# A change to a kernel

A Trainium2 kernel in raw Bass. Each change is traced through the code before it is run; then its result is given, and at the end why.

## The inputs

The reference program's inputs, by name, type and shape:

~~~text
x: float32 [8, 1024, 64]
adj: int32 [1024, 1024]
L0_gnn_W: float32 [64, 64]
L0_gnn_a: float32 [128, 1]
L1_gnn_W_self: float32 [64, 64]
L1_gnn_b_self: float32 [64]
L1_gnn_W_neigh: float32 [64, 64]
L1_gnn_b_neigh: float32 [64]
L1_gnn_ln_gamma: float32 [64]
L1_gnn_ln_beta: float32 [64]
L2_gnn_w0: float32 [1, 1]
L2_gnn_b0: float32 [1]
L2_gnn_wa: float32 [64]
L2_gnn_ba: float32 [64]
L3_gnn_W: float32 [64, 64]
L3_gnn_a: float32 [128, 1]
~~~

## The kernel

This version passes the check below.

~~~python
from contextlib import ExitStack
import concourse.bass as bass
from concourse import mybir
ALU = mybir.AluOpType
ACT = mybir.ActivationFunctionType
F32 = mybir.dt.float32
BF16 = mybir.dt.bfloat16
I32 = mybir.dt.int32
AX_X = mybir.AxisListType.X
P = 128
ATT0, MEAN, CHAN, ATT3 = range(4)
LAYERS = 4
EPS = 1e-5
SLOPE = 0.2
BIG = float(2.0 ** 100)
BIG_E = float(2.0 ** 80)
def build(nc, x_in, adj_in, w_in, out):
    B, N, D = x_in.shape
    T = N // P
    G = D + 2
    V = D + 1
    VQ = 2 * V
    CH = T // 2
    SPLIT = 2
    NR = 6
    with ExitStack() as ctx:
        def sb(name, shape, dt=F32):
            return ctx.enter_context(nc.sbuf_tensor(name, shape, dt))
        def ps(name, shape):
            return ctx.enter_context(nc.psum_tensor(name, shape, F32))
        def sem(name):
            return ctx.enter_context(nc.semaphore(name))
        x = sb("x", [P, B, T, D])
        maskT = sb("maskT", [P, T, N], BF16)
        nmaskT = sb("nmaskT", [P, T, N], BF16)
        deg = sb("deg", [P, T])
        deg1 = sb("deg1", [P, T])
        rdeg = sb("rdeg", [P, T])
        lone = sb("lone", [P, T])
        some = sb("some", [P, T])
        base = sb("base", [P, T, D])
        ones = sb("ones", [P, P])
        ident = sb("ident", [P, P])
        identb = sb("identb", [P, P], BF16)
        onesb = sb("onesb", [P, 1], BF16)
        avg = sb("avg", [P, 1])
        mhalf = sb("mhalf", [P, T])
        mone = sb("mone", [P, 1])
        rows = sb("rows", [1, NR * D + 2])
        par_rows = sb("par_rows", [P, NR * D + 2])
        k0 = sb("k0", [P, 1])
        b0 = sb("b0", [P, 1])
        wnat = [sb(f"wnat{g}", [D, D]) for g in range(2)]
        wtr = [sb(f"wtr{g}", [D, D]) for g in range(2)]
        acol = [sb(f"acol{g}", [D, 2]) for g in range(2)]
        arep = [sb(f"arep{g}", [D, P]) for g in range(2)]
        wext = [sb(f"wext{g}", [P, 2 * G]) for g in range(2)]
        wconv = sb("wconv", [P, 4 * D])
        wstack = [sb(f"wstack{g}", [P, D]) for g in range(2)]
        w1rep = [sb(f"w1rep{g}", [P, P]) for g in range(2)]
        lnsum = sb("lnsum", [P, T])
        cent = sb("cent", [P, T, D])
        sq = sb("sq", [P, T, D])
        var = sb("var", [P, T])
        vare = sb("vare", [P, T])
        rstd = sb("rstd", [P, T])
        h = sb("h", [P, 2, T, D])
        hT = sb("hT", [P, T // 2, P])
        hp = sb("hp", [P, 2, T, G + 2])
        s1bc = sb("s1bc", [P, N])
        hc = sb("hc", [P, 2, T, 2 * D])
        ab = sb("ab", [P, T, D])
        rl = sb("rl", [P, T, D])
        sp = sb("sp", [P, T, D])
        feat = sb("feat", [P, 2, T, D])
        sc = sb("sc", [P, 2, T, D])
        selfp = sb("selfp", [P, 2, T, D])
        smx = sb("smx", [P, P])
        mcol = sb("mcol", [D, 1])
        diag = sb("diag", [D, 2 * D])
        hsum = sb("hsum", [P, 2])
        hm = sb("hm", [P, 2, D])
        s2big = sb("s2big", [P, 2, T])
        z08 = sb("z08", [P, T])
        pre = sb("pre", [P, 4, T])
        ex = sb("ex", [P, 2, 4, T])
        vq = sb("vq", [P, 2, T])
        ee = sb("ee", [P, T, D])
        reach = sb("reach", [P, T, N], BF16)
        C = sb("C", [P, 2, T, N], BF16)
        miss = sb("miss", [P, 2, SPLIT, N], BF16)
        adj = C[:].rearrange("p a t n -> p (a t n)").bitcast(I32).rearrange("p (t n) -> p t n", t=T)
        mask = nmaskT
        top = sb("top", [P, 2, T, VQ])
        rest = sb("rest", [P, 2, T, VQ])
        low = sb("low", [P, 2, T, VQ], BF16)
        num = sb("num", [P, 2, T, VQ])
        den = sb("den", [P, T])
        rden = sb("rden", [P, T, D])
        att = sb("att", [P, T, D])
        em1 = sb("em1", [P, T, D])
        en = sb("en", [P, T, D])
        so = sb("so", [P, T, D])
        conv = sb("conv", [P, T, D])
        sr = sb("sr", [P, T, D])
        osum = sb("osum", [P, T])
        ovar = sb("ovar", [P, T])
        ovare = sb("ovare", [P, T])
        orstd = sb("orstd", [P, T])
        oc, osq = em1, en
        acc = ps("acc", [P, CH, 512])
        tp = ps("tp", [P, 2, 512])
        pj = ps("pj", [P, 2, 512])
        MEANS = P
        MAXIMA = P + D
        DEG = 2 * VQ
        def mask_bank(t):
            return acc[:, t % CH].bitcast(BF16).rearrange("p (j i) -> p j i", i=P)
        names = """x_in0 x_in1 x_in2 w_in row_in const_g ident_g identb_g rows_ps rows_sb wt_ps wt_sb arep_sb wa_ps wa_sb
            mask_nat mask_tr maskT_dve maskT_act acc_free nmask_dve nmask_act deg_ps deg_sb deg1_sb base_sb base2_sb scal_sb
            ln_sum ln_cent ln_sq ln_ss ln_var ln_rstd h_done tr_done hT_done pj_done s1_done hp_done s1bc_done hc_done
            ab_done e1_done ln1_done rl_done feat_done sc1_done sc_done
            self_done smx_done mxt_done mcol_done diag_done mbc_done hm_done s2big_done z08_done pre_done ex_done
            vq_done reach_done c_done miss_done scm_done ee_done chE_done topcopy_done top_done rest_done low_done main_done
            diff_done den_done rden_done att_done filled_done pos_done en_done em1_done
            conv_done conv_relu_done osum_done ocent_done osq_done oss_done ovar_done orstd_done
            onorm_done ogamma_done obeta_done x_done out_done""".split() + [f"adj_in{k}" for k in range(T // 2)]
        S = {n: sem(n) for n in names}
        def item(l, b):
            return B * l + b + 1
        def att_item(l, b):
            return B * (l // 3) + b + 1
        def avg_item(l, b):
            return B * (0, 0, 1, 2)[l] + b + 1
        def tr_item(l, b):
            return B * (0, 1, 1, 2)[l] + b + 1
        def freed(l, b, c):
            return CH * (item(l, b) - 1) + c
        def upper(t):
            return t.bitcast(BF16).rearrange("p t (v two) -> p t v two", two=2)[:, :, :, 1]
        def spread(t, d):
            return t.unsqueeze(2).to_broadcast([P, t.shape[1], d])
        def along(r):
            return r.unsqueeze(1).to_broadcast([P, T, r.shape[1]])
        width = (VQ, D, 2 * D, VQ)
        ATT = (ATT0, ATT3)
        def very_first(it):
            return isinstance(it[1], int) and it == (0, 0)
        def par_row(n):
            return par_rows[:, n * D:(n + 1) * D]
        B_SELF, B_NEIGH, GAMMA, BETA, WA, BA = range(NR)
        def walk(step):
            def walk_layer(l, fori):
                nxt = (lambda b: (l + 1, b)) if l + 1 < LAYERS else (lambda b: None)
                step((l, 2), (l, 1), (l, 0), (l - 1, B - 1) if l else None, 0)
                step((l, 3), (l, 2), (l, 1), (l, 0), 1)
                with fori(2, B - 3, 2) as b:
                    step((l, b + 2), (l, b + 1), (l, b), (l, b - 1), 0)
                    step((l, b + 3), (l, b + 2), (l, b + 1), (l, b), 1)
                step(nxt(0), (l, B - 1), (l, B - 2), (l, B - 3), 0)
                step(nxt(1), nxt(0), (l, B - 1), (l, B - 2), 1)
            return walk_layer
        def run(eng, step):
            walk_layer = walk(step)
            for l in range(LAYERS):
                walk_layer(l, eng.Fori)
            step(None, None, None, (LAYERS - 1, B - 1), 0)
        block = ctx.enter_context(nc.Block())
        @block.sync
        def _(sync):
            xv = x_in.rearrange("b (p t) d -> p b (t d)", t=T)
            xs = x[:].rearrange("p b t d -> p b (t d)")
            sync.dma_start(xs[:, 0:1], xv[:, 0:1]).then_inc(S["x_in0"], 16)
            for g, (w, a) in enumerate(((w_in["L0_gnn_W"], w_in["L0_gnn_a"]), (w_in["L3_gnn_W"], w_in["L3_gnn_a"]))):
                sync.dma_start(wnat[g][:], w).then_inc(S["w_in"], 16)
                for c in range(2):
                    sync.dma_start(acol[g][:, c:c + 1], a[c * D:(c + 1) * D, :]).then_inc(S["w_in"], 16)
            sync.dma_start(xs[:, 1:2], xv[:, 1:2]).then_inc(S["x_in1"], 16)
            for n, name in enumerate(("L1_gnn_b_self", "L1_gnn_b_neigh", "L1_gnn_ln_gamma", "L1_gnn_ln_beta",
                                      "L2_gnn_wa", "L2_gnn_ba")):
                sync.dma_start(rows[0:1, n * D:(n + 1) * D], w_in[name].rearrange("(o d) -> o d", o=1)).then_inc(S["row_in"], 16)
            sync.dma_start(rows[0:1, NR * D:NR * D + 1], w_in["L2_gnn_w0"]).then_inc(S["row_in"], 16)
            sync.dma_start(rows[0:1, NR * D + 1:NR * D + 2],
                           w_in["L2_gnn_b0"].rearrange("(o d) -> o d", o=1)).then_inc(S["row_in"], 16)
            sync.wait_ge(S["const_g"], 1)
            for half in range(2):
                q, o = slice(half * D, half * D + D), half * 2 * D
                sync.dma_start(wconv[q, o:o + D], w_in["L1_gnn_W_self"]).then_inc(S["row_in"], 16)
                sync.dma_start(wconv[q, o + D:o + 2 * D], w_in["L1_gnn_W_neigh"]).then_inc(S["row_in"], 16)
            sync.dma_start(xs[:, 2:B], xv[:, 2:B]).then_inc(S["x_in2"], 16)
            ov = out.rearrange("b (p t) d -> p b (t d)", t=T)
            for b in range(B):
                sync.wait_ge(S["x_done"], item(ATT3, b))
                sync.dma_start(ov[:, b:b + 1], xs[:, b:b + 1]).then_inc(S["out_done"], 16)
            sync.wait_ge(S["out_done"], 16 * B)
        W_IN, ROW_IN = 16 * 6, 16 * 12
        @block.gpsimd
        def _(pool):
            g = nc.gpsimd
            g.memset(ones[:], 1.0)
            g.memset(onesb[:], 1.0)
            g.memset(avg[:], 1.0 / N)
            g.memset(mhalf[:], -0.5)
            g.memset(mone[:], -1.0)
            g.memset(smx[:], 0.0)
            g.memset(wext[0][:], 0.0)
            g.memset(wext[1][:], 0.0)
            g.memset(wconv[:], 0.0)
            g.memset(hp[:, :, :, G:G + 1], 1.0)
            g.memset(ident[:], 0.0).then_inc(S["const_g"], 1)
            pool.wait_ge(S["const_g"], 1)
            g.affine_select(out=ident[:], in_=ident[:], compare_op=ALU.not_equal, fill=1.0, base=0,
                            pattern=[[-1, P]], channel_multiplier=1).then_inc(S["ident_g"], 1)
            pool.wait_ge(S["ident_g"], 1)
            g.tensor_copy(identb[:], ident[:]).then_inc(S["identb_g"], 1)
            def rstd_A(a):
                if not a:
                    return
                pool.wait_ge(S["ln_var"], item(*a))
                g.tensor_tensor(rstd[:], vare[:], mhalf[:], ALU.pow).then_inc(S["ln_rstd"], 1)
            def rstd_F(f):
                if not f or f[0] != MEAN:
                    return
                pool.wait_ge(S["ovar_done"], f[1] + 1)
                g.tensor_tensor(orstd[:], ovare[:], mhalf[:], ALU.pow).then_inc(S["orstd_done"], 1)
            def step(a, b, m, f, half):
                rstd_A(a)
                rstd_F(f)
            rstd_A((0, 0))
            rstd_A((0, 1))
            run(pool, step)
        @block.vector
        def _(dve):
            v = nc.vector
            def sum_A(a):
                if not a:
                    return
                l, b = a
                if l == 0:
                    dve.wait_ge(S[f"x_in{b}" if isinstance(b, int) and b < 2 else "x_in2"], 16)
                else:
                    dve.wait_ge(S["x_done"], item(l - 1, b))
                v.tensor_reduce(lnsum[:], x[:, b], AX_X, ALU.add).then_inc(S["ln_sum"], 1)
            def cent_A(a):
                if not a:
                    return
                dve.wait_ge(S["ln_sum"], item(*a))
                v.scalar_tensor_tensor(out=cent[:], in0=spread(lnsum[:], D), scalar=-1.0 / D, in1=x[:, a[1]],
                                       op0=ALU.mult, op1=ALU.add).then_inc(S["ln_cent"], 1)
            def var_A(a):
                if not a:
                    return
                dve.wait_ge(S["ln_sq"], item(*a))
                v.tensor_reduce(var[:], sq[:], AX_X, ALU.add).then_inc(S["ln_ss"], 1)
                dve.wait_ge(S["ln_ss"], item(*a))
                v.tensor_scalar(vare[:], var[:], EPS, None, ALU.add).then_inc(S["ln_var"], 1)
            def h_A(a, par):
                if not a:
                    return
                dve.wait_ge(S["ln_rstd"], item(*a))
                v.scalar_tensor_tensor(out=h[:, par], in0=cent[:], scalar=0.0, in1=spread(rstd[:], D),
                                       op0=ALU.max, op1=ALU.mult).then_inc(S["h_done"], 1)
            def feat_A(a, par):
                if not a or a[0] != CHAN:
                    return
                n = a[1] + 1
                dve.wait_ge(S["ln1_done"], n)
                v.tensor_tensor(feat[:, par], rl[:], sp[:], ALU.add).then_inc(S["feat_done"], 1)
                dve.wait_ge(S["feat_done"], n)
                v.tensor_tensor(sc[:, par], feat[:, par], along(par_row(WA)), ALU.mult).then_inc(S["sc1_done"], 1)
                dve.wait_ge(S["sc1_done"], n)
                v.tensor_tensor(sc[:, par], sc[:, par], along(par_row(BA)), ALU.add).then_inc(S["sc_done"], 1)
            def max_B(b, par):
                if not b or b[0] == MEAN:
                    return
                if b[0] in ATT:
                    s2 = hp[:, par, :, 1]
                    dve.wait_ge(S["hp_done"], att_item(*b))
                    v.tensor_scalar(s2big[:, par], s2, BIG, None, ALU.mult).then_inc(S["s2big_done"], 1)
                    v.tensor_reduce(smx[:, 0:1], s2, AX_X, ALU.max).then_inc(S["smx_done"], 1)
                else:
                    dve.wait_ge(S["sc_done"], b[1] + 1)
                    v.tensor_reduce(smx[:, 0:D], sc[:, par].rearrange("p t d -> p d t"), AX_X, ALU.max)\
                        .then_inc(S["smx_done"], 1)
            def diag_B(b):
                if not b or b[0] == MEAN:
                    return
                r = D if b[0] == CHAN else 1
                n = avg_item(*b)
                dve.wait_ge(S["mxt_done"], n)
                v.tensor_reduce(mcol[0:r], pj[0:r, 1, 0:P], AX_X, ALU.max).then_inc(S["mcol_done"], 1)
                if b[0] == CHAN:
                    v.tensor_scalar(diag[:, 0:D], ident[0:D, 0:D], pj[0:D, 0, 0:1], None, ALU.mult)
                    dve.wait_ge(S["mcol_done"], n)
                    v.tensor_scalar(diag[:, D:2 * D], ident[0:D, 0:D], mcol[:], None, ALU.mult).then_inc(S["diag_done"], 1)
            def shift_B(b, par):
                if not b or b[0] == MEAN:
                    return
                dve.wait_ge(S["mbc_done"], avg_item(*b))
                if b[0] in ATT:
                    s1, s2 = hp[:, par, :, 0], hp[:, par, :, 1]
                    top_s = pj[:, 1, MAXIMA:MAXIMA + 1]
                    v.tensor_scalar(z08[:], s1, top_s, 1.0 - SLOPE, ALU.add, ALU.mult).then_inc(S["z08_done"], 1)
                    v.tensor_scalar(pre[:, 0], s2, top_s, 0.5, ALU.subtract, ALU.mult)
                    v.tensor_scalar(pre[:, 1], s2, top_s, SLOPE, ALU.subtract, ALU.mult)
                    dve.wait_ge(S["z08_done"], att_item(*b))
                    v.tensor_scalar(pre[:, 2], z08[:], 0.0, None, ALU.min)
                    v.tensor_scalar(pre[:, 3], z08[:], -1.0, 0.0, ALU.mult, ALU.min).then_inc(S["pre_done"], 1)
                else:
                    v.tensor_tensor(sc[:, par], sc[:, par], along(pj[:, 1, MAXIMA:MAXIMA + D]), ALU.subtract)\
                        .then_inc(S["scm_done"], 1)
            def hm_B(b, f, par):
                if not b or b[0] == MEAN:
                    return
                if f and f[0] != MEAN:
                    dve.wait_ge(S["filled_done"], avg_item(*f))
                scale = 1.0 / N if b[0] in ATT else 1.0
                v.tensor_scalar(hm[:, par], pj[:, 1, MEANS:MEANS + D], scale, None, ALU.mult).then_inc(S["hm_done"], 1)
            def cmp_B(b, par, j0, j1):
                if not b or b[0] not in ATT:
                    return
                for j in range(j0, j1):
                    dve.wait_ge(S["reach_done"], T * (att_item(*b) - 1) + j + 1)
                    v.tensor_tensor(C[:, par, j], reach[:, j], maskT[:, j], ALU.min).then_inc(S["c_done"], 1)
            def miss_B(b, par, j):
                if not b or b[0] not in ATT:
                    return
                dve.wait_ge(S["c_done"], T * (att_item(*b) - 1) + j + 1)
                v.tensor_tensor(miss[:, par, j], C[:, par, j], nmaskT[:, j], ALU.add).then_inc(S["miss_done"], 1)
            def self_B(b, f, par):
                if not b or b[0] != MEAN:
                    return
                dve.wait_ge(S["hc_done"], b[1] + 1)
                if f and f[0] == MEAN:
                    dve.wait_ge(S["conv_done"], f[1] + 1)
                v.tensor_tensor(selfp[:, par], hc[:, par, :, 0:D], base[:], ALU.add).then_inc(S["self_done"], 1)
            def top_B(b, par):
                if not b or b[0] == MEAN:
                    return
                if b[0] in ATT:
                    n = att_item(*b)
                    dve.wait_ge(S["ex_done"], n)
                    v.scalar_tensor_tensor(out=vq[:, 0], in0=ex[:, par, 0], scalar=BIG, in1=ex[:, par, 0],
                                           op0=ALU.mult, op1=ALU.mult)
                    v.tensor_scalar(vq[:, 1], ex[:, par, 1], BIG, None, ALU.mult).then_inc(S["vq_done"], 1)
                    dve.wait_ge(S["vq_done"], n)
                    h1 = hp[:, par, :, 2:2 + V]
                    v.tensor_tensor(top[:, par, :, 0:V], h1, spread(vq[:, 0], V), ALU.mult)
                    v.tensor_tensor(top[:, par, :, V:VQ], h1, spread(vq[:, 1], V), ALU.mult).then_inc(S["top_done"], 1)
                else:
                    dve.wait_ge(S["chE_done"], b[1] + 1)
                    v.tensor_tensor(top[:, par, :, 0:D], top[:, par, :, D:2 * D], feat[:, par], ALU.mult)\
                        .then_inc(S["top_done"], 1)
            def rest_B(b, par):
                if not b:
                    return
                w = width[b[0]]
                if b[0] == MEAN:
                    dve.wait_ge(S["topcopy_done"], b[1] + 1)
                else:
                    dve.wait_ge(S["top_done"], avg_item(*b))
                v.tensor_tensor(rest[:, par, :, 0:w], top[:, par, :, 0:w], upper(top[:, par])[:, :, 0:w],
                                ALU.subtract).then_inc(S["rest_done"], 1)
            def low_B(b, par):
                if not b:
                    return
                w = width[b[0]]
                dve.wait_ge(S["rest_done"], item(*b))
                v.tensor_tensor(low[:, par, :, 0:w], rest[:, par, :, 0:w], upper(rest[:, par])[:, :, 0:w],
                                ALU.subtract).then_inc(S["low_done"], 1)
            def diff_F(f, par):
                if not f:
                    return
                dve.wait_ge(S["acc_free"], freed(*f, CH))
                if f[0] in ATT:
                    v.tensor_tensor(num[:, par, :, 0:V], num[:, par, :, 0:V], num[:, par, :, V:VQ], ALU.subtract)\
                        .then_inc(S["diff_done"], 1)
                if f[0] == MEAN:
                    v.tensor_tensor(conv[:], num[:, par, :, 0:D], selfp[:, par], ALU.add).then_inc(S["conv_done"], 1)
            def fill(f, par):
                v.copy_predicated(num[:, par, :, 0:D], spread(lone[:].bitcast(I32), D), along(hm[:, par]))\
                    .then_inc(S["filled_done"], 1)
            def rden_F(f, par):
                if not f:
                    return
                if f[0] in ATT:
                    n = att_item(*f)
                    dve.wait_ge(S["diff_done"], n)
                    v.tensor_tensor(den[:], num[:, par, :, D], lone[:], ALU.add).then_inc(S["den_done"], 1)
                    fill(f, par)
                    dve.wait_ge(S["den_done"], n)
                    v.reciprocal(rden[:, :, 0], den[:]).then_inc(S["rden_done"], 1)
                if f[0] == CHAN:
                    v.reciprocal(rden[:], num[:, par, :, D:2 * D]).then_inc(S["rden_done"], 1)
                    fill(f, par)
                if f[0] == MEAN:
                    dve.wait_ge(S["conv_relu_done"], f[1] + 1)
                    v.tensor_reduce(osum[:], sr[:], AX_X, ALU.add).then_inc(S["osum_done"], 1)
            def att_F(f, par):
                if not f:
                    return
                if f[0] != MEAN:
                    r = spread(rden[:, :, 0], D) if f[0] in ATT else rden[:]
                    dve.wait_ge(S["rden_done"], avg_item(*f))
                    dve.wait_ge(S["filled_done"], avg_item(*f))
                    v.tensor_tensor(att[:], num[:, par, :, 0:D], r, ALU.mult).then_inc(S["att_done"], 1)
                if f[0] == MEAN:
                    dve.wait_ge(S["osum_done"], f[1] + 1)
                    v.scalar_tensor_tensor(out=oc[:], in0=spread(osum[:], D), scalar=-1.0 / D, in1=sr[:],
                                           op0=ALU.mult, op1=ALU.add).then_inc(S["ocent_done"], 1)
            def ovar_F(f):
                if f and f[0] == MEAN:
                    dve.wait_ge(S["osq_done"], f[1] + 1)
                    v.tensor_reduce(ovar[:], osq[:], AX_X, ALU.add).then_inc(S["oss_done"], 1)
                    dve.wait_ge(S["oss_done"], f[1] + 1)
                    v.tensor_scalar(ovare[:], ovar[:], EPS, None, ALU.add).then_inc(S["ovar_done"], 1)
            def pos_F(f):
                if f and f[0] == ATT0:
                    dve.wait_ge(S["att_done"], avg_item(*f))
                    v.scalar_tensor_tensor(out=so[:], in0=att[:], scalar=0.0, in1=x[:, f[1]], op0=ALU.max, op1=ALU.add)\
                        .then_inc(S["pos_done"], 1)
            def scale_F(f):
                if f and f[0] == MEAN:
                    n = f[1] + 1
                    dve.wait_ge(S["orstd_done"], n)
                    v.tensor_tensor(oc[:], oc[:], spread(orstd[:], D), ALU.mult).then_inc(S["onorm_done"], 1)
                    dve.wait_ge(S["onorm_done"], n)
                    v.tensor_tensor(oc[:], oc[:], along(par_row(GAMMA)), ALU.mult).then_inc(S["ogamma_done"], 1)
            def beta_F(f):
                if f and f[0] == MEAN:
                    dve.wait_ge(S["ogamma_done"], f[1] + 1)
                    v.tensor_tensor(oc[:], oc[:], along(par_row(BETA)), ALU.add).then_inc(S["obeta_done"], 1)
            def x_F(f):
                if not f:
                    return
                l, b = f
                xb = x[:, b]
                if l == ATT0:
                    dve.wait_ge(S["pos_done"], b + 1)
                    dve.wait_ge(S["em1_done"], b + 1)
                    v.scalar_tensor_tensor(out=xb, in0=em1[:], scalar=0.0, in1=so[:], op0=ALU.min, op1=ALU.add)\
                        .then_inc(S["x_done"], 1)
                if l == MEAN:
                    dve.wait_ge(S["obeta_done"], b + 1)
                    v.tensor_tensor(xb, oc[:], xb, ALU.add).then_inc(S["x_done"], 1)
                if l == CHAN:
                    dve.wait_ge(S["att_done"], avg_item(l, b))
                    v.tensor_tensor(xb, att[:], xb, ALU.add).then_inc(S["x_done"], 1)
                if l == ATT3:
                    dve.wait_ge(S["att_done"], avg_item(l, b))
                    v.scalar_tensor_tensor(out=xb, in0=att[:], scalar=0.0, in1=xb, op0=ALU.max, op1=ALU.add)\
                        .then_inc(S["x_done"], 1)
            def step(a, b, m, f, half):
                other = 1 - half
                max_B(b, other)
                sum_A(a)
                diff_F(f, other)
                cent_A(a)
                cmp_B(b, other, 0, 1)
                rden_F(f, other)
                diag_B(b)
                cmp_B(b, other, 1, 2)
                miss_B(b, other, 0)
                att_F(f, other)
                var_A(a)
                cmp_B(b, other, 2, 3)
                miss_B(b, other, 1)
                shift_B(b, other)
                self_B(b, f, other)
                ovar_F(f)
                if b and b[0] == MEAN:
                    rest_B(b, other)
                pos_F(f)
                hm_B(b, f, other)
                cmp_B(b, other, 3, 4)
                h_A(a, half)
                if b and b[0] == MEAN:
                    low_B(b, other)
                scale_F(f)
                top_B(b, other)
                cmp_B(b, other, 4, 5)
                beta_F(f)
                if b and b[0] != MEAN:
                    rest_B(b, other)
                cmp_B(b, other, 5, 6)
                x_F(f)
                if b and b[0] != MEAN:
                    low_B(b, other)
                cmp_B(b, other, 6, T)
                feat_A(a, half)
            for g in range(2):
                dve.wait_ge(S["w_in"], W_IN)
                v.tensor_copy(arep[g][:], acol[g][:, 0:1].to_broadcast([D, P])).then_inc(S["arep_sb"], 1)
            for g in range(2):
                dve.wait_ge(S["wt_ps"], g + 1)
                v.tensor_copy(wtr[g][:], acc[0:D, g, 0:D]).then_inc(S["wt_sb"], 1)
            dve.wait_ge(S["const_g"], 1)
            sum_A((0, 0))
            cent_A((0, 0))
            for g in range(2):
                dve.wait_ge(S["wa_ps"], g + 1)
                for half in range(2):
                    q, o = slice(half * D, half * D + D), half * G
                    v.tensor_copy(wext[g][q, o:o + 2], acc[0:D, g, 128:130])
                    v.tensor_copy(w1rep[g][q], acc[0:D, g, 256:256 + P])
                    v.tensor_copy(wstack[g][q], wnat[g][:] if g == 0 else wtr[g][:])
                    last = v.tensor_copy(wext[g][q, o + 2:o + G], wnat[g][:] if g == 0 else wtr[g][:])
                last.then_inc(S["wa_sb"], 1)
            var_A((0, 0))
            h_A((0, 0), 0)
            sum_A((0, 1))
            cent_A((0, 1))
            def mask_part(t):
                dve.wait_ge(S[f"adj_in{t // 2}"], 16)
                v.tensor_scalar(mask[:, t], adj[:, t], 0.0, None, ALU.is_gt).then_inc(S["mask_nat"], 1)
            def maskT_part(t):
                dve.wait_ge(S["mask_tr"], t + 1)
                v.tensor_copy(maskT[:, :, t * P:(t + 1) * P], mask_bank(t)).then_inc(S["maskT_dve"], 1)
            mask_part(0)
            mask_part(1)
            maskT_part(0)
            dve.wait_ge(S["rows_ps"], 1)
            v.tensor_copy(par_rows[:], acc[:, 2, 0:NR * D + 2]).then_inc(S["rows_sb"], 1)
            dve.wait_ge(S["rows_sb"], 1)
            v.tensor_scalar(k0[:], par_rows[:, NR * D:NR * D + 1], 0.7071067811865476, None, ALU.mult)
            v.tensor_copy(b0[:], par_rows[:, NR * D + 1:NR * D + 2]).then_inc(S["scal_sb"], 1)
            var_A((0, 1))
            max_B((0, 0), 0)
            maskT_part(1)
            mask_part(2)
            mask_part(3)
            diag_B((0, 0))
            h_A((0, 1), 1)
            maskT_part(2)
            mask_part(4)
            shift_B((0, 0), 0)
            hm_B((0, 0), None, 0)
            mask_part(5)
            maskT_part(4)
            top_B((0, 0), 0)
            mask_part(6)
            mask_part(7)
            maskT_part(5)
            rest_B((0, 0), 0)
            maskT_part(6)
            low_B((0, 0), 0)
            dve.wait_ge(S["maskT_act"], 2)
            dve.wait_ge(S["maskT_dve"], T - 2)
            for t in range(T - 2):
                v.tensor_scalar(nmaskT[:, t], maskT[:, t], -1.0, None, ALU.mult).then_inc(S["nmask_dve"], 1)
            cmp_B((0, 0), 0, 0, T)
            dve.wait_ge(S["nmask_act"], 2)
            dve.wait_ge(S["nmask_dve"], T - 2)
            for j in range(SPLIT):
                miss_B((0, 0), 0, j)
            dve.wait_ge(S["deg_ps"], 1)
            v.tensor_copy(deg[:], acc[:, CH - 1, DEG:DEG + T]).then_inc(S["deg_sb"], 1)
            dve.wait_ge(S["deg_sb"], 1)
            v.tensor_scalar(lone[:], deg[:], 0.0, None, ALU.is_equal)
            v.tensor_scalar(some[:], deg[:], 0.0, None, ALU.is_gt)
            v.tensor_scalar(deg1[:], deg[:], 1.0, None, ALU.max).then_inc(S["deg1_sb"], 1)
            dve.wait_ge(S["deg1_sb"], 1)
            v.reciprocal(rdeg[:], deg1[:])
            v.tensor_tensor(base[:], along(par_row(B_NEIGH)), spread(some[:], D), ALU.mult).then_inc(S["base_sb"], 1)
            dve.wait_ge(S["base_sb"], 1)
            v.tensor_tensor(base[:], base[:], along(par_row(B_SELF)), ALU.add).then_inc(S["base2_sb"], 1)
            dve.wait_ge(S["base2_sb"], 1)
            run(dve, step)
        @block.scalar
        def _(act):
            s = nc.scalar
            def sq_A(a):
                if a:
                    act.wait_ge(S["ln_cent"], item(*a))
                    s.activation(sq[:], cent[:], ACT.Square, scale=float(D) ** -0.5).then_inc(S["ln_sq"], 1)
            def hT_A(a, par):
                if a and a[0] != CHAN:
                    act.wait_ge(S["tr_done"], tr_item(*a))
                    s.activation(hT[:].rearrange("p k n -> p (k n)"), tp[:, 0], ACT.Copy,
                                 accum_out=hsum[:, par:par + 1]).then_inc(S["hT_done"], 1)
            def hp_A(a, par):
                if not a or a[0] == CHAN:
                    return
                act.wait_ge(S["pj_done"], tr_item(*a))
                g, o = (2 * D, hc[:, par]) if a[0] == MEAN else (G, hp[:, par, :, 0:G])
                s.activation(o.rearrange("p (k t) g -> p k t g", k=2),
                             pj[:, :, 0:T // 2 * g].rearrange("p k (t g) -> p k t g", g=g), ACT.Copy)\
                    .then_inc(S["hc_done" if a[0] == MEAN else "hp_done"], 1)
            def s1_A(a):
                if a and a[0] in ATT:
                    if not very_first(a):
                        act.wait_ge(S["reach_done"], T * (att_item(*a) - 1))
                    act.wait_ge(S["s1_done"], att_item(*a))
                    s.activation(s1bc[:].rearrange("p (t k n) -> p k t n", k=2, n=P),
                                 tp[:].rearrange("p k (t n) -> p k t n", n=P), ACT.Copy).then_inc(S["s1bc_done"], 1)
            def soft_A(a, par):
                if not a or a[0] != CHAN:
                    return
                n = a[1] + 1
                act.wait_ge(S["h_done"], item(*a))
                s.activation(ab[:], h[:, par], ACT.Abs, scale=k0[:], bias=b0[:]).then_inc(S["ab_done"], 1)
                s.activation(rl[:], h[:, par], ACT.Relu, scale=k0[:], bias=b0[:]).then_inc(S["rl_done"], 1)
                act.wait_ge(S["ab_done"], n)
                s.activation(sp[:], ab[:], ACT.Exp, scale=-1.0).then_inc(S["e1_done"], 1)
                act.wait_ge(S["e1_done"], n)
                s.activation(sp[:], sp[:], ACT.Ln, bias=1.0).then_inc(S["ln1_done"], 1)
            def top_B(b, par):
                if b and b[0] == MEAN:
                    act.wait_ge(S["hc_done"], b[1] + 1)
                    s.activation(top[:, par, :, 0:D], hc[:, par, :, D:2 * D], ACT.Copy).then_inc(S["topcopy_done"], 1)
            def ex_B(b, par):
                if b and b[0] in ATT:
                    act.wait_ge(S["pre_done"], att_item(*b))
                    s.activation(ex[:, par], pre[:], ACT.Exp).then_inc(S["ex_done"], 1)
            def reach_B(b, par, j0, j1):
                if not b or b[0] not in ATT:
                    return
                n = att_item(*b)
                if j0 == 0:
                    act.wait_ge(S["s2big_done"], n)
                    act.wait_ge(S["s1bc_done"], n)
                for j in range(j0, j1):
                    s.activation(reach[:, j], s1bc[:], ACT.Relu, scale=BIG, bias=s2big[:, par, j:j + 1])\
                        .then_inc(S["reach_done"], 1)
            def ee_B(b, par):
                if b and b[0] == CHAN:
                    act.wait_ge(S["scm_done"], b[1] + 1)
                    s.activation(ee[:], sc[:, par], ACT.Exp, scale=0.5).then_inc(S["ee_done"], 1)
                    act.wait_ge(S["ee_done"], b[1] + 1)
                    s.activation(top[:, par, :, D:2 * D], ee[:], ACT.Square, scale=BIG_E ** 0.5).then_inc(S["chE_done"], 1)
            def evac_M(m, par, c):
                if not m:
                    return
                l = m[0]
                act.wait_ge(S["main_done"], CH * (item(*m) - 1) + c + 1)
                for t in range(2 * c, 2 * c + 2):
                    o = t % 2 * VQ
                    if l in ATT:
                        s.activation(num[:, par, t, 0:V], acc[:, c, o:o + V], ACT.Copy, scale=ex[:, par, 2, t:t + 1])
                        last = s.activation(num[:, par, t, V:VQ], acc[:, c, o + V:o + VQ], ACT.Copy,
                                            scale=ex[:, par, 3, t:t + 1])
                    if l == MEAN:
                        last = s.activation(num[:, par, t, 0:D], acc[:, c, o:o + D], ACT.Copy, scale=rdeg[:, t:t + 1])
                    if l == CHAN:
                        s.activation(num[:, par, t, 0:D], acc[:, c, o:o + D], ACT.Copy)
                        last = s.activation(num[:, par, t, D:2 * D], acc[:, c, o + D:o + 2 * D], ACT.Identity,
                                            bias=lone[:, t:t + 1])
                last.then_inc(S["acc_free"], 1)
            def relu_F(f):
                if f and f[0] == MEAN:
                    act.wait_ge(S["conv_done"], f[1] + 1)
                    s.activation(sr[:], conv[:], ACT.Relu).then_inc(S["conv_relu_done"], 1)
            def sq_F(f):
                if f and f[0] == MEAN:
                    act.wait_ge(S["ocent_done"], f[1] + 1)
                    s.activation(osq[:], oc[:], ACT.Square, scale=float(D) ** -0.5).then_inc(S["osq_done"], 1)
            def elu_F(f):
                if f and f[0] == ATT0:
                    act.wait_ge(S["att_done"], avg_item(*f))
                    s.activation(en[:], att[:], ACT.Exp).then_inc(S["en_done"], 1)
                    act.wait_ge(S["en_done"], f[1] + 1)
                    s.activation(em1[:], en[:], ACT.Identity, bias=mone[:]).then_inc(S["em1_done"], 1)
            def step(a, b, m, f, half):
                other = 1 - half
                reach_B(b, other, 0, 1)
                top_B(b, other)
                relu_F(f)
                sq_A(a)
                reach_B(b, other, 1, 3)
                evac_M(m, half, 0)
                sq_F(f)
                ee_B(b, other)
                reach_B(b, other, 3, 4)
                ex_B(b, other)
                elu_F(f)
                evac_M(m, half, 1)
                if m and m[0] == MEAN:
                    evac_M(m, half, 2)
                    evac_M(m, half, 3)
                reach_B(b, other, 4, 5)
                hT_A(a, half)
                reach_B(b, other, 5, 7)
                if m and m[0] != MEAN:
                    evac_M(m, half, 2)
                hp_A(a, half)
                reach_B(b, other, 7, T)
                s1_A(a)
                soft_A(a, half)
                if m and m[0] != MEAN:
                    evac_M(m, half, 3)
            def maskT_part(t):
                act.wait_ge(S["mask_tr"], t + 1)
                s.activation(maskT[:, :, t * P:(t + 1) * P], mask_bank(t), ACT.Copy).then_inc(S["maskT_act"], 1)
            av = adj_in.rearrange("(p t) n -> p t n", t=T)
            for t in range(0, T, 2):
                act.dma_start(adj[:, t:t + 2], av[:, t:t + 2]).then_inc(S[f"adj_in{t // 2}"], 16)
            sq_A((0, 0))
            hT_A((0, 0), 0)
            hp_A((0, 0), 0)
            sq_A((0, 1))
            s1_A((0, 0))
            reach_B((0, 0), 0, 0, 1)
            ex_B((0, 0), 0)
            hT_A((0, 1), 1)
            maskT_part(3)
            reach_B((0, 0), 0, 1, 3)
            hp_A((0, 1), 1)
            reach_B((0, 0), 0, 3, 6)
            maskT_part(7)
            reach_B((0, 0), 0, 6, T)
            act.wait_ge(S["maskT_act"], 2)
            act.wait_ge(S["maskT_dve"], T - 2)
            for t in range(T - 2, T):
                s.activation(nmaskT[:, t], maskT[:, t], ACT.Copy, scale=-1.0).then_inc(S["nmask_act"], 1)
            s1_A((0, 1))
            run(act, step)
        @block.tensor
        def _(pe):
            mm = nc.tensor.matmul
            def tr_A(a, par):
                if not a or a[0] == CHAN:
                    return
                if not very_first(a):
                    pe.wait_ge(S["s1bc_done"], B if a[0] == MEAN else att_item(*a) - 1)
                pe.wait_ge(S["h_done"], item(*a))
                for t in range(T // 2):
                    last = nc.tensor.transpose(tp[:, 0, t * P:(t + 1) * P],
                                               h[:, par, 2 * t:2 * t + 2].rearrange("p t d -> p (t d)"), ident[:])
                last.then_inc(S["tr_done"], 1)
            def proj_A(a, b):
                if not a or a[0] == CHAN:
                    return
                if b and b[0] != MEAN:
                    pe.wait_ge(S["hm_done"], avg_item(*b))
                if b and b[0] == MEAN:
                    pe.wait_ge(S["hc_done"], b[1] + 1)
                w = wconv if a[0] == MEAN else wext[a[0] // 3]
                g = 4 * D if a[0] == MEAN else 2 * G
                pe.wait_ge(S["hT_done"], tr_item(*a))
                for t in range(T // 2):
                    o = t % 2 * g
                    last = mm(pj[:, t // 2, o:o + g], hT[:, t], w[:, 0:g], start=True, stop=True)
                last.then_inc(S["pj_done"], 1)
            def s1_A(a):
                if a and a[0] in ATT:
                    for k in range(2):
                        q = slice(k * D, k * D + D)
                        last = mm(tp[:, k], w1rep[a[0] // 3][q], hT[q].rearrange("p t n -> p (t n)"), start=True, stop=True)
                    last.then_inc(S["s1_done"], 1)
            def mxt_B(b, par):
                if not b or b[0] == MEAN:
                    return
                pe.wait_ge(S["smx_done"], avg_item(*b))
                last = nc.tensor.transpose(pj[:, 1, 0:P], smx[:], ident[:])
                if b[0] == CHAN:
                    for t in range(T):
                        last = mm(pj[0:D, 0, 0:1], feat[:, par, t], avg[:], start=(t == 0), stop=(t == T - 1))
                last.then_inc(S["mxt_done"], 1)
            def mbc_B(b, par):
                if not b or b[0] == MEAN:
                    return
                if b[0] == CHAN:
                    pe.wait_ge(S["diag_done"], b[1] + 1)
                    last = mm(pj[:, 1, MEANS:MEANS + 2 * D], ones[0:D], diag[:], start=True, stop=True)
                else:
                    pe.wait_ge(S["mcol_done"], avg_item(*b))
                    mm(pj[:, 1, MAXIMA:MAXIMA + 1], ones[0:1], mcol[0:1], start=True, stop=True)
                    last = mm(pj[:, 1, MEANS:MEANS + D], hsum[:, par:par + 1].to_broadcast([P, P]), wstack[b[0] // 3][:],
                              start=True, stop=True)
                last.then_inc(S["mbc_done"], 1)
            def main_M(m, par, i):
                if not m:
                    return
                l = m[0]
                c, w, o = i // 2, width[l], i % 2 * VQ
                if i == 0:
                    pe.wait_ge(S["low_done"], item(*m))
                if i % 2 == 0 and not very_first(m):
                    pe.wait_ge(S["acc_free"], freed(*m, c + 1 - CH))
                if i == T - 2 and very_first(m):
                    pe.wait_ge(S["deg_sb"], 1)
                cuts = (upper(top[:, par]), upper(rest[:, par]), low[:, par])
                rowt = slice(i * P, (i + 1) * P)
                if l in ATT:
                    for j in [*range(SPLIT, T), *range(SPLIT)]:
                        if i == 0:
                            pe.wait_ge(S["c_done"], T * (att_item(*m) - 1) + j + 1)
                        wj = V if j < SPLIT else VQ
                        for s_ in range(3):
                            mm(acc[:, c, o:o + wj], C[:, par, j, rowt], cuts[s_][:, j, 0:wj],
                               start=(j == SPLIT and s_ == 0), stop=False)
                    if i == 0:
                        pe.wait_ge(S["miss_done"], SPLIT * att_item(*m))
                        if very_first(m):
                            pe.wait_ge(S["nmask_dve"], T - 2)
                            pe.wait_ge(S["nmask_act"], 2)
                    for j in range(T):
                        lhs = miss[:, par, j, rowt] if j < SPLIT else nmaskT[:, j, rowt]
                        for s_ in range(3):
                            last = mm(acc[:, c, o + V:o + VQ], lhs, cuts[s_][:, j, V:VQ],
                                      start=False, stop=(j == T - 1 and s_ == 2))
                else:
                    for j in range(T):
                        for s_ in range(3):
                            last = mm(acc[:, c, o:o + w], maskT[:, j, rowt], cuts[s_][:, j, 0:w],
                                      start=(j == 0 and s_ == 0), stop=(j == T - 1 and s_ == 2))
                if i % 2 == 1:
                    last.then_inc(S["main_done"], 1)
            def step(a, b, m, f, half):
                other = 1 - half
                wide = m and m[0] in ATT
                main_M(m, half, 0)
                main_M(m, half, 1)
                if wide:
                    mxt_B(b, other)
                main_M(m, half, 2)
                if wide:
                    mbc_B(b, other)
                main_M(m, half, 3)
                if not wide:
                    mxt_B(b, other)
                main_M(m, half, 4)
                if wide:
                    tr_A(a, half)
                main_M(m, half, 5)
                if not wide:
                    mbc_B(b, other)
                if wide:
                    proj_A(a, b)
                main_M(m, half, 6)
                if wide:
                    s1_A(a)
                main_M(m, half, 7)
                if not wide:
                    tr_A(a, half)
                    proj_A(a, b)
                    s1_A(a)
            pe.wait_ge(S["identb_g"], 1)
            pe.wait_ge(S["w_in"], W_IN)
            for g in range(2):
                nc.tensor.transpose(acc[0:D, g, 0:D], wnat[g][:], ident[0:D, 0:D]).then_inc(S["wt_ps"], 1)
            pe.wait_ge(S["arep_sb"], 2)
            for g in range(2):
                pe.wait_ge(S["wt_sb"], g + 1)
                w = wtr[g] if g == 0 else wnat[g]
                mm(acc[0:D, g, 128:130], w[:], acol[g][:], start=True, stop=True)
                mm(acc[0:D, g, 256:256 + P], w[:], arep[g][:], start=True, stop=True).then_inc(S["wa_ps"], 1)
            pe.wait_ge(S["wa_sb"], 2)
            def mask_tr(t):
                pe.wait_ge(S["mask_nat"], t + 1)
                if t == 2:
                    pe.wait_ge(S["rows_sb"], 1)
                if t >= CH:
                    if t == T - 1:
                        pe.wait_ge(S["maskT_act"], 1)
                    else:
                        pe.wait_ge(S["maskT_dve"], t - CH + 1)
                for j in range(T):
                    last = nc.tensor.transpose(acc[:, t % CH].bitcast(BF16)[:, j * P:(j + 1) * P],
                                               mask[:, t].rearrange("p (q j) -> p j q", j=T)[:, j], identb[:])
                last.then_inc(S["mask_tr"], 1)
            tr_A((0, 0), 0)
            proj_A((0, 0), None)
            s1_A((0, 0))
            mask_tr(0)
            mask_tr(1)
            pe.wait_ge(S["row_in"], ROW_IN)
            mm(acc[:, 2, 0:NR * D + 2], ones[0:1, :], rows[:], start=True, stop=True).then_inc(S["rows_ps"], 1)
            mxt_B((0, 0), 0)
            mbc_B((0, 0), 0)
            mask_tr(2)
            mask_tr(3)
            tr_A((0, 1), 1)
            mask_tr(4)
            proj_A((0, 1), (0, 0))
            mask_tr(5)
            s1_A((0, 1))
            mask_tr(6)
            mask_tr(7)
            pe.wait_ge(S["maskT_act"], 2)
            pe.wait_ge(S["maskT_dve"], T - 2)
            for i in range(T):
                for j in range(T):
                    last = mm(acc[:, CH - 1, DEG + i:DEG + i + 1], maskT[:, j, i * P:(i + 1) * P], onesb[:],
                              start=(j == 0), stop=(j == T - 1))
            last.then_inc(S["deg_ps"], 1)
            run(pe, step)
_WEIGHTS = ['L0_gnn_W', 'L0_gnn_a', 'L1_gnn_W_self', 'L1_gnn_b_self', 'L1_gnn_W_neigh', 'L1_gnn_b_neigh',
            'L1_gnn_ln_gamma', 'L1_gnn_ln_beta', 'L2_gnn_w0', 'L2_gnn_b0', 'L2_gnn_wa', 'L2_gnn_ba',
            'L3_gnn_W', 'L3_gnn_a']
def kernel(**inputs):
    import numpy as _np
    import concourse.bacc as _bacc
    from concourse import mybir as _mybir
    from concourse.bass_utils import run_bass_kernel_spmd as _run
    nc = _bacc.Bacc("TRN2", target_bir_lowering=False, num_devices=1)
    arrays, aps = {}, {}
    for name in ['x', 'adj'] + _WEIGHTS:
        a = _np.ascontiguousarray(inputs[name])
        arrays[f"in_{name}"] = a
        aps[name] = nc.dram_tensor(f"in_{name}", a.shape, _mybir.dt.from_np(a.dtype), kind="ExternalInput").ap()
    o = nc.dram_tensor("out_x", inputs['x'].shape, _mybir.dt.float32, kind="ExternalOutput").ap()
    build(nc, aps['x'], aps['adj'], {n: aps[n] for n in _WEIGHTS}, o)
    r = _run(nc, [arrays], core_ids=[0])
    return r.results[0]["out_x"]
~~~

## The check

Each version is built for the chip and then run in the instruction-level simulator with its race detector on. The run must end, and the outputs must be finite and agree with the reference within bounds. A version can fail by a data race, a semaphore race, a deadlock, NaN or inf, wrong values, a read of memory that it has not written, or a refusal by the build. The simulator fills memory that was never written with NaN and refuses most reads of bytes that still belong to an earlier tile. The race detector takes semaphore waits and drains, with what follows from them, as order. Queue order serves between TensorE's matmuls and transposes, except in the row-tile case below; on another engine it does not order a compute instruction's write after an earlier compute instruction's read, whatever the distance. It also counts as data races, when nothing orders them, two engines on one PSUM bank and 32-partition quadrant, reads included; two matmuls from different row tiles of one tiling mode into one bank and quadrant; and two Pool instructions in which different Q7 cores both read or both write the same 16 partitions, the cores being counted from each operand's start partition. A wait on an engine's compute instruction covers its earlier compute instructions. Most reads of SBUF or PSUM bytes last written under another tensor's name are refused, padding included.

## Change 1, to the kernel above

~~~diff
--- before.py
+++ after.py
@@ -171,10 +171,6 @@
             xv = x_in.rearrange("b (p t) d -> p b (t d)", t=T)
             xs = x[:].rearrange("p b t d -> p b (t d)")
             sync.dma_start(xs[:, 0:1], xv[:, 0:1]).then_inc(S["x_in0"], 16)
-            for g, (w, a) in enumerate(((w_in["L0_gnn_W"], w_in["L0_gnn_a"]), (w_in["L3_gnn_W"], w_in["L3_gnn_a"]))):
-                sync.dma_start(wnat[g][:], w).then_inc(S["w_in"], 16)
-                for c in range(2):
-                    sync.dma_start(acol[g][:, c:c + 1], a[c * D:(c + 1) * D, :]).then_inc(S["w_in"], 16)
             sync.dma_start(xs[:, 1:2], xv[:, 1:2]).then_inc(S["x_in1"], 16)
             for n, name in enumerate(("L1_gnn_b_self", "L1_gnn_b_neigh", "L1_gnn_ln_gamma", "L1_gnn_ln_beta",
                                       "L2_gnn_wa", "L2_gnn_ba")):
@@ -452,42 +448,58 @@
                         .then_inc(S["x_done"], 1)
             def step(a, b, m, f, half):
                 other = 1 - half
+                to_mean, late = b and b[0] == MEAN, b and f and b[0] == f[0] == CHAN
                 max_B(b, other)
                 sum_A(a)
                 diff_F(f, other)
                 cent_A(a)
+                if to_mean:
+                    self_B(b, f, other)
                 cmp_B(b, other, 0, 1)
-                rden_F(f, other)
+                if not late:
+                    rden_F(f, other)
                 diag_B(b)
                 cmp_B(b, other, 1, 2)
                 miss_B(b, other, 0)
-                att_F(f, other)
+                if not late:
+                    att_F(f, other)
                 var_A(a)
                 cmp_B(b, other, 2, 3)
                 miss_B(b, other, 1)
                 shift_B(b, other)
-                self_B(b, f, other)
-                ovar_F(f)
-                if b and b[0] == MEAN:
+                if not late:
+                    ovar_F(f)
+                if to_mean:
                     rest_B(b, other)
-                pos_F(f)
-                hm_B(b, f, other)
+                if not late:
+                    pos_F(f)
+                    hm_B(b, f, other)
                 cmp_B(b, other, 3, 4)
                 h_A(a, half)
-                if b and b[0] == MEAN:
+                if to_mean:
                     low_B(b, other)
-                scale_F(f)
+                if not late:
+                    scale_F(f)
                 top_B(b, other)
                 cmp_B(b, other, 4, 5)
-                beta_F(f)
-                if b and b[0] != MEAN:
+                if not late:
+                    beta_F(f)
+                if not to_mean:
                     rest_B(b, other)
                 cmp_B(b, other, 5, 6)
-                x_F(f)
-                if b and b[0] != MEAN:
+                if not late:
+                    x_F(f)
+                if not to_mean:
                     low_B(b, other)
                 cmp_B(b, other, 6, T)
-                feat_A(a, half)
+                if late:
+                    rden_F(f, other)
+                    att_F(f, other)
+                    hm_B(b, f, other)
+                    feat_A(a, half)
+                    x_F(f)
+                else:
+                    feat_A(a, half)
             for g in range(2):
                 dve.wait_ge(S["w_in"], W_IN)
                 v.tensor_copy(arep[g][:], acol[g][:, 0:1].to_broadcast([D, P])).then_inc(S["arep_sb"], 1)
@@ -632,6 +644,8 @@
                 if not m:
                     return
                 l = m[0]
+                if c == 0 and (l == CHAN or l == ATT3 and isinstance(m[1], int) and m[1] < 2):
+                    act.wait_ge(S["x_done"], item(*m) - 2)
                 act.wait_ge(S["main_done"], CH * (item(*m) - 1) + c + 1)
                 for t in range(2 * c, 2 * c + 2):
                     o = t % 2 * VQ
@@ -663,8 +677,8 @@
             def step(a, b, m, f, half):
                 other = 1 - half
                 reach_B(b, other, 0, 1)
+                relu_F(f)
                 top_B(b, other)
-                relu_F(f)
                 sq_A(a)
                 reach_B(b, other, 1, 3)
                 evac_M(m, half, 0)
@@ -692,6 +706,10 @@
                 act.wait_ge(S["mask_tr"], t + 1)
                 s.activation(maskT[:, :, t * P:(t + 1) * P], mask_bank(t), ACT.Copy).then_inc(S["maskT_act"], 1)
             av = adj_in.rearrange("(p t) n -> p t n", t=T)
+            for g, (w, a) in enumerate(((w_in["L0_gnn_W"], w_in["L0_gnn_a"]), (w_in["L3_gnn_W"], w_in["L3_gnn_a"]))):
+                act.dma_start(wnat[g][:], w).then_inc(S["w_in"], 16)
+                for c in range(2):
+                    act.dma_start(acol[g][:, c:c + 1], a[c * D:(c + 1) * D, :]).then_inc(S["w_in"], 16)
             for t in range(0, T, 2):
                 act.dma_start(adj[:, t:t + 2], av[:, t:t + 2]).then_inc(S[f"adj_in{t // 2}"], 16)
             sq_A((0, 0))
~~~

### Trace

1. Hunks, in order.
- Sync: six `w_in` DMAs (`wnat[g]`, `acol[g]` columns) leave the sync queue.
- Vector `step`: new flags `to_mean` and `late`. `self_B` moves up to just after `cent_A`. When `late`, `rden_F`, `att_F`, `hm_B` and `x_F` go to the end of the step. Buffers: `selfp`, `num`, `rden`, `hm`, `att`, `x`, and PSUM `pj` bank 1.
- Scalar `evac_M`: new wait on `x_done` for `c == 0`.
- Scalar `step`: `relu_F` before `top_B`. Buffers `sr`, `top`.
- Scalar prologue: the six `w_in` DMAs appear before the `adj` loads.

2. Weight DMAs. Is the count still whole? Two values of g with one `wnat` and two `acol` DMAs give 6 x 16 = 96 = `W_IN`. Both waiters ask for the full `W_IN`, so no partial count is trusted. The Trainium skill's DMA page says only the full increment means the data has landed, and here nothing waits for less. The `act` queue already issues DMAs with plain dtypes. Nothing earlier touches `wnat` or `acol`. Closed.

3. When is `late` true? Step k of a layer has b one item ahead of m, and f one behind. For CHAN, the first step has b=(2,1), m=(2,0), f=(1,B-1): not late. The second has b=(2,2), m=(2,1), f=(2,0): late. The Fori steps have b=(2,b+1) or (2,b+2) and f=(2,b-1) or (2,b): both late. The next has b=(2,B-1), f=(2,B-3), a=(3,0): late. The last has b=(3,0), f=(2,B-2): not late. With b or f None the flag is falsy, and the layer entries are Python ints. In late steps the skipped `ovar_F`, `pos_F`, `scale_F`, `beta_F` all return without work for a CHAN f, and `hm_B` is called once on either branch.

4. Can `evac_M` overwrite `num` before the delayed reads? In late step s, f uses `num[:, other]`; in step s+1, m is step s's b, with half equal to that parity, so ACT writes the same buffer. Its path was `main_done`, hence PE's `low_done` wait, hence DVE up to `low_B(b)`. Now `low_B` precedes `rden_F`, so that path no longer covers the reads. The added line is `act.wait_ge(S["x_done"], item(*m) - 2)`.
With m=(2,2): item-2 = 2B+1 = item(2,0), the f of the preceding step. With a middle m=(2,b): item(2,b-2), again the preceding f. With m=(2,B-1): item(2,B-3), the last late f. `x_F(f)` comes after `rden_F`, `fill` and `att_F`, and a wait on its increment covers them. The wait stands at c=0, ahead of every write to that half, and c=1 to 3 follow on the same queue. For m=(3,0) and (3,1) the targets are item(2,B-2) and item(2,B-1), both done in the preceding step. In Fori bodies with ATT3, `isinstance(m[1], int)` is false; there the preceding step is not late, so `low_B` still follows `att_F`. The race is closed by the new wait.

5. Can the new wait deadlock? ACT in step s+1 needs DVE's step-s `x_F`. Before it DVE needs, in step s: `mxt_done`, `ln_sq`, `mbc_done`, `ln_rstd`, `chE_done`, `ln1_done`, `acc_free` of f. ACT's `ee_B` and `soft_A` of step s precede ACT's step s+1. PE's `mxt_B` and `mbc_B` of step s need `smx_done` and `diag_done`, which DVE issues early in step s. ACT's step-s `evac_M` needs `main_done` of step s, which rests on `low_done` from step s-1 and earlier `acc_free`. No edge points forward to step s+1. For m=(3,1) the preceding DVE step also needs `reach_done` up to T, all issued by ACT in that preceding step. No cycle.

6. Late `hm_B`: who else touches `pj` bank 1? In late steps with a CHAN, `tr_A`, `proj_A` and `hp_A` return. The next PE write there is `mxt_B` in step s+1, after `smx_done`, which `max_B` increments after `hm_B` on the vector queue. With a=(3,0), `proj_A` waits `hm_done` for b=(2,B-1), and `hp_A` waits `pj_done`. The Trainium skill's PSUM page warns to guard by bank and quadrant; these waits do that. PE reaches this `proj_A` only at the end of its step, and `hm_B` depends on nothing later from PE.

7. `hm` itself: `fill` reads `hm[:, other]`, and `hm_B` then rewrites it. The line `dve.wait_ge(S["filled_done"], avg_item(*f))` holds for f[0]=CHAN, and `fill` is now issued just before in the same step. The value read was written two steps back; later own-engine waits, `cent_A` on `ln_sum` among them, complete that earlier write.

8. Same-engine hazards at the end of a late step. The vector page says the pipeline drain does not make a read-after-write safe, so semaphores are needed. `att_F` waits `rden_done` and `filled_done`; `x_F` waits `att_done`. The next `att_F` overwrites `att` after step s's `x_F` read it: in step s+1 `cent_A` waits `ln_sum` of a later vector instruction, and a exists in every late step and in the one following. `rden` is rewritten under the same cover. `feat_A` now precedes `x_F`, but it uses `feat`, `sc`, `rl`, `sp`, none of which `x_F` touches. The earlier readers of `feat[:, half]` and `sc[:, half]` (PE, ACT, DVE) end before `mxt_done`, `chE_done` and `top_done`, all waited on by DVE.

9. Delayed `x_done`: does `sum_A` starve? In the late step with a=(3,0) it needs item(2,0), from a much earlier step; the next, a=(3,1), needs item(2,1). Sync waits only on ATT3 items. No stall.

10. Early `self_B`. With f MEAN it overwrites `selfp[:, other]`, which `diff_F` has just read; it waits `conv_done` of f, from `diff_F` earlier in the step. `hc_done` comes from ACT's previous step, whose PE `proj_A` needs only `hm_done` or `hc_done` already due. The next overwrite of that `hc` half waits for `pj_done`, which follows `h_done` of the next step, later than this read. With f ATT0 no earlier `selfp` reader of that half is open.

11. `relu_F` before `top_B`. `relu_F` waits `conv_done`, issued by `diff_F` before `self_B` and `rest_B`, so DVE never waits on `topcopy_done` first. Overwriting `sr` follows the previous step's readers, since `conv_done` is a later vector increment. `top_B` still follows `main_done` of the former reader, waited on in the preceding ACT step.

12. Weighing. No fault was met. The riskiest new access is ACT's write of `num[:, par]` against the delayed CHAN reads, closed by the `x_done` wait whose index matches at first, middle and last trips. The forecast is that the version passes.

Verdict before the run: it passes the check (chance of passing: 92 in 100).

### Result

The version passed the check.

## Why change 1 passed

A near version deadlocked:

~~~text
DeadlockException: Deadlock detected!
simulate(): machine quiescent with 33 timeline(s) still parked — deadlock:
  core 0 I-1060: parked on SemWait { wait: SyncWait { sync_type: semaphore, id: 166, ant_name: Some("chE_done"), wait_mode: sem_ge_imm, wait_value: Some(1), wait_reg: None }, receive_overhead_ns: 7 }
  core 0 I-165: parked on SemWait { wait: SyncWait { sync_type: semaphore, id: 186, ant_name: Some("ovar_done"), wait_mode: sem_ge_imm, wait_value: Some(7), wait_reg: None }, receive_overhead_ns: 35 }
[cut]
~~~

From that version to this one:

~~~diff
--- before.py
+++ after.py
@@ -449,5 +449,5 @@
             def step(a, b, m, f, half):
                 other = 1 - half
-                to_mean, to_chan = b and b[0] == MEAN, b and b[0] == CHAN
+                to_mean, late = b and b[0] == MEAN, b and f and b[0] == f[0] == CHAN
                 max_B(b, other)
                 sum_A(a)
@@ -457,10 +457,10 @@
                     self_B(b, f, other)
                 cmp_B(b, other, 0, 1)
-                if not to_chan:
+                if not late:
                     rden_F(f, other)
                 diag_B(b)
                 cmp_B(b, other, 1, 2)
                 miss_B(b, other, 0)
-                if not to_chan:
+                if not late:
                     att_F(f, other)
                 var_A(a)
@@ -468,9 +468,9 @@
                 miss_B(b, other, 1)
                 shift_B(b, other)
-                if not to_chan:
+                if not late:
                     ovar_F(f)
                 if to_mean:
                     rest_B(b, other)
-                if not to_chan:
+                if not late:
                     pos_F(f)
                     hm_B(b, f, other)
@@ -479,26 +479,23 @@
                 if to_mean:
                     low_B(b, other)
-                if not to_chan:
+                if not late:
                     scale_F(f)
                 top_B(b, other)
                 cmp_B(b, other, 4, 5)
-                if not to_chan:
+                if not late:
                     beta_F(f)
                 if not to_mean:
                     rest_B(b, other)
                 cmp_B(b, other, 5, 6)
-                if not to_chan:
+                if not late:
                     x_F(f)
                 if not to_mean:
                     low_B(b, other)
                 cmp_B(b, other, 6, T)
-                if to_chan:
+                if late:
                     rden_F(f, other)
                     att_F(f, other)
                     hm_B(b, f, other)
                     feat_A(a, half)
-                    ovar_F(f)
-                    scale_F(f)
-                    beta_F(f)
                     x_F(f)
                 else:
~~~

It holds because `late` requires both `b` and `f` to be CHAN: `b and f and b[0] == f[0] == CHAN`. The weak place is the layer boundary, where `b` is already CHAN while `f` is still MEAN.

In the last step of layer 1, `b` is (2,0) and `f` is (1,B-2). ACT issues `sq_F(f)`, which waits on `ocent_done`, before `ee_B(b)`, which leads to `chE_done`. The vector queue must therefore issue `att_F(f)`, the source of `ocent_done`, before `top_B(b)`, which waits on `chE_done`. In this version the step is not late, so `rden_F` and `att_F` stay early.

The near version tested only `b`, through `to_chan`, so both moved behind `top_B`. The vector queue then waited on `chE_done` and ACT on `ocent_done`, each for the other. The message fits: `chE_done` at 1 is `b[1] + 1` for (2,0), and `ovar_done` at 7 is Pool's `f[1] + 1` for (1,6), the deferred `ovar_F`; together they imply B = 8. I-1060 is the vector wait, since the only wait on `chE_done` in the code is in the vector `top_B`; the ACT wait is not among the printed lines.

In late steps `sq_F(f)` does nothing, so deferral closes no such cycle. The later `num` reads are covered by `act.wait_ge(S["x_done"], item(*m) - 2)`; a version without it is not run.

On a chip. No chip run of this version is shown, and a pass in the simulator leaves that open.

The trace in hindsight. The forecast was right. Step 3 decided it by finding the first step of layer 2, with `b` CHAN and `f` MEAN, not late, and step 4 by the `x_done` indices. Step 3 did not list the step before it, the last of layer 1 with `b` at (2,0), where the near version hung; the same test makes it not late. Step 5 tested the deadlock only around the new `x_done` wait; the order of `sq_F` before `ee_B`, on which the near version hung, was never followed.

Step 10 is false in "needs only hm_done or hc_done already due": `proj_A` also has `pe.wait_ge(S["hT_done"], tr_item(*a))`. That wait is met by ACT within the same earlier step, so the conclusion stands.

The pass settles, for the simulator, the delayed reads of `num` and `pj` and the earlier `self_B`. No step rested on left-out lines.

To carry over. When work for an older item is deferred behind a newer item's wait on one queue, check each mixed step at a layer boundary: the engine that feeds that wait may first need the deferred work. The condition for deferring can then test both items, as `late` does here.
